# Pacing the GpSimd gathers of the later batch tiles with filler memsets in a DLRM interaction tower

A Trainium2 kernel in raw Bass, reviewed for correctness before it was run.

## The reference

~~~python
import numpy as np
import jax
import jax.numpy as jnp
def _softmax(x, axis=-1):
    return jax.nn.softmax(x, axis=axis)
def _gelu(x):
    return jax.nn.gelu(x, approximate=True)
def _silu(x):
    return jax.nn.silu(x)
def _sigmoid(x):
    return jax.nn.sigmoid(x)
def _layernorm(x, axis=-1, eps=1e-05):
    m = jnp.mean(x, axis=axis, keepdims=True)
    v = jnp.var(x, axis=axis, keepdims=True)
    return (x - m) / jnp.sqrt(v + eps)
def _scatter_add(tgt, idx, src, axis=0):
    return tgt.at[idx].add(src)
def _segment_sum(src, seg, n):
    return jax.ops.segment_sum(src, seg, n)
kernel_name = 'mk_dlrm_tower_d1_rec_r8_e07e4a'
def setup_inputs(seed: int=0):
    np.random.seed(seed)
    _w = jnp.asarray
    def _rec_inputs():
        import jax
        import jax.numpy as jnp
        _tk = jax.random.key(seed)
        dense_ctx = jax.random.normal(jax.random.fold_in(_tk, 190), (512, 16), jnp.float32)
        ids = jnp.stack([jax.random.randint(jax.random.fold_in(_tk, 200 + f), (512,), 0, v, jnp.int32) for f, v in enumerate([1250, 12500, 1250, 1250, 1000, 1000, 1000, 12500, 12500, 125000, 1000, 1250, 12500, 12500, 1000, 1250, 12500, 1250, 1000, 1250, 12500, 12500, 1000, 1000, 1000, 1250, 1250])], axis=1)
        tbl_0 = 0.05 * jax.random.normal(jax.random.fold_in(_tk, 500 + 0), (1250, 128), jnp.float32)
        tbl_1 = 0.05 * jax.random.normal(jax.random.fold_in(_tk, 500 + 1), (12500, 128), jnp.float32)
        tbl_2 = 0.05 * jax.random.normal(jax.random.fold_in(_tk, 500 + 2), (1250, 128), jnp.float32)
        tbl_3 = 0.05 * jax.random.normal(jax.random.fold_in(_tk, 500 + 3), (1250, 128), jnp.float32)
        tbl_4 = 0.05 * jax.random.normal(jax.random.fold_in(_tk, 500 + 4), (1000, 128), jnp.float32)
        tbl_5 = 0.05 * jax.random.normal(jax.random.fold_in(_tk, 500 + 5), (1000, 128), jnp.float32)
        tbl_6 = 0.05 * jax.random.normal(jax.random.fold_in(_tk, 500 + 6), (1000, 128), jnp.float32)
        tbl_7 = 0.05 * jax.random.normal(jax.random.fold_in(_tk, 500 + 7), (12500, 128), jnp.float32)
        tbl_8 = 0.05 * jax.random.normal(jax.random.fold_in(_tk, 500 + 8), (12500, 128), jnp.float32)
        tbl_9 = 0.05 * jax.random.normal(jax.random.fold_in(_tk, 500 + 9), (125000, 128), jnp.float32)
        tbl_10 = 0.05 * jax.random.normal(jax.random.fold_in(_tk, 500 + 10), (1000, 128), jnp.float32)
        tbl_11 = 0.05 * jax.random.normal(jax.random.fold_in(_tk, 500 + 11), (1250, 128), jnp.float32)
        tbl_12 = 0.05 * jax.random.normal(jax.random.fold_in(_tk, 500 + 12), (12500, 128), jnp.float32)
        tbl_13 = 0.05 * jax.random.normal(jax.random.fold_in(_tk, 500 + 13), (12500, 128), jnp.float32)
        tbl_14 = 0.05 * jax.random.normal(jax.random.fold_in(_tk, 500 + 14), (1000, 128), jnp.float32)
        tbl_15 = 0.05 * jax.random.normal(jax.random.fold_in(_tk, 500 + 15), (1250, 128), jnp.float32)
        tbl_16 = 0.05 * jax.random.normal(jax.random.fold_in(_tk, 500 + 16), (12500, 128), jnp.float32)
        tbl_17 = 0.05 * jax.random.normal(jax.random.fold_in(_tk, 500 + 17), (1250, 128), jnp.float32)
        tbl_18 = 0.05 * jax.random.normal(jax.random.fold_in(_tk, 500 + 18), (1000, 128), jnp.float32)
        tbl_19 = 0.05 * jax.random.normal(jax.random.fold_in(_tk, 500 + 19), (1250, 128), jnp.float32)
        tbl_20 = 0.05 * jax.random.normal(jax.random.fold_in(_tk, 500 + 20), (12500, 128), jnp.float32)
        tbl_21 = 0.05 * jax.random.normal(jax.random.fold_in(_tk, 500 + 21), (12500, 128), jnp.float32)
        tbl_22 = 0.05 * jax.random.normal(jax.random.fold_in(_tk, 500 + 22), (1000, 128), jnp.float32)
        tbl_23 = 0.05 * jax.random.normal(jax.random.fold_in(_tk, 500 + 23), (1000, 128), jnp.float32)
        tbl_24 = 0.05 * jax.random.normal(jax.random.fold_in(_tk, 500 + 24), (1000, 128), jnp.float32)
        tbl_25 = 0.05 * jax.random.normal(jax.random.fold_in(_tk, 500 + 25), (1250, 128), jnp.float32)
        tbl_26 = 0.05 * jax.random.normal(jax.random.fold_in(_tk, 500 + 26), (1250, 128), jnp.float32)
        _rk = jax.random.fold_in(_tk, 7)
        W_top1 = 0.0521996 * jax.random.normal(jax.random.fold_in(_tk, 801), (367, 512), jnp.float32)
        W_top2 = 0.0441942 * jax.random.normal(jax.random.fold_in(_tk, 802), (512, 256), jnp.float32)
        W_top3 = 0.0625 * jax.random.normal(jax.random.fold_in(_tk, 803), (256, 1), jnp.float32)
        b_top1 = jnp.zeros((512,), jnp.float32)
        b_top2 = jnp.zeros((256,), jnp.float32)
        return (dense_ctx, ids, tbl_0, tbl_1, tbl_2, tbl_3, tbl_4, tbl_5, tbl_6, tbl_7, tbl_8, tbl_9, tbl_10, tbl_11, tbl_12, tbl_13, tbl_14, tbl_15, tbl_16, tbl_17, tbl_18, tbl_19, tbl_20, tbl_21, tbl_22, tbl_23, tbl_24, tbl_25, tbl_26, W_top1, b_top1, W_top2, b_top2, W_top3)
    dense_ctx, ids, tbl_0, tbl_1, tbl_2, tbl_3, tbl_4, tbl_5, tbl_6, tbl_7, tbl_8, tbl_9, tbl_10, tbl_11, tbl_12, tbl_13, tbl_14, tbl_15, tbl_16, tbl_17, tbl_18, tbl_19, tbl_20, tbl_21, tbl_22, tbl_23, tbl_24, tbl_25, tbl_26, W_top1, b_top1, W_top2, b_top2, W_top3 = _rec_inputs()
    def _L0_rec_setup():
        import jax, jax.numpy as jnp
        import numpy as np
        key = jax.random.key(seed)
        B, F, D = (2048, 27, 128)
        inputs = jax.random.normal(key, (B, F, D), dtype=jnp.float32)
        return {'inputs': inputs, 'num_feas': F}
    _L0_rec_all = _L0_rec_setup()
    _L0_rec_in = {k: v for k, v in _L0_rec_all.items() if k in ()}
    del _L0_rec_all
    return {'dense_ctx': dense_ctx, 'ids': ids, 'tbl_0': tbl_0, 'tbl_1': tbl_1, 'tbl_2': tbl_2, 'tbl_3': tbl_3, 'tbl_4': tbl_4, 'tbl_5': tbl_5, 'tbl_6': tbl_6, 'tbl_7': tbl_7, 'tbl_8': tbl_8, 'tbl_9': tbl_9, 'tbl_10': tbl_10, 'tbl_11': tbl_11, 'tbl_12': tbl_12, 'tbl_13': tbl_13, 'tbl_14': tbl_14, 'tbl_15': tbl_15, 'tbl_16': tbl_16, 'tbl_17': tbl_17, 'tbl_18': tbl_18, 'tbl_19': tbl_19, 'tbl_20': tbl_20, 'tbl_21': tbl_21, 'tbl_22': tbl_22, 'tbl_23': tbl_23, 'tbl_24': tbl_24, 'tbl_25': tbl_25, 'tbl_26': tbl_26, 'W_top1': W_top1, 'b_top1': b_top1, 'W_top2': W_top2, 'b_top2': b_top2, 'W_top3': W_top3}
def reference(dense_ctx, ids, tbl_0, tbl_1, tbl_2, tbl_3, tbl_4, tbl_5, tbl_6, tbl_7, tbl_8, tbl_9, tbl_10, tbl_11, tbl_12, tbl_13, tbl_14, tbl_15, tbl_16, tbl_17, tbl_18, tbl_19, tbl_20, tbl_21, tbl_22, tbl_23, tbl_24, tbl_25, tbl_26, W_top1, b_top1, W_top2, b_top2, W_top3):
    import jax
    import jax.numpy as jnp
    def _L0_rec_ref(inputs, num_feas):
        import jax, jax.numpy as jnp
        import numpy as np
        dot_products = jnp.einsum('bnd,bmd->bnm', inputs, inputs)
        r, c = np.tril_indices(num_feas, k=-1)
        flat_interactions = dot_products[:, c, r]
        return flat_interactions
    e = jnp.stack([tbl_0[ids[:, 0]], tbl_1[ids[:, 1]], tbl_2[ids[:, 2]], tbl_3[ids[:, 3]], tbl_4[ids[:, 4]], tbl_5[ids[:, 5]], tbl_6[ids[:, 6]], tbl_7[ids[:, 7]], tbl_8[ids[:, 8]], tbl_9[ids[:, 9]], tbl_10[ids[:, 10]], tbl_11[ids[:, 11]], tbl_12[ids[:, 12]], tbl_13[ids[:, 13]], tbl_14[ids[:, 14]], tbl_15[ids[:, 15]], tbl_16[ids[:, 16]], tbl_17[ids[:, 17]], tbl_18[ids[:, 18]], tbl_19[ids[:, 19]], tbl_20[ids[:, 20]], tbl_21[ids[:, 21]], tbl_22[ids[:, 22]], tbl_23[ids[:, 23]], tbl_24[ids[:, 24]], tbl_25[ids[:, 25]], tbl_26[ids[:, 26]]], axis=1)
    z = _L0_rec_ref(e, 27)
    z = z.reshape(z.shape[0], -1)
    h = jnp.concatenate([z, dense_ctx], axis=1)
    h = jnp.maximum(h @ W_top1 + b_top1, 0.0)
    h = jnp.maximum(h @ W_top2 + b_top2, 0.0)
    y = h @ W_top3
    return y
_drawn_inputs = setup_inputs
def setup_inputs(seed=0):
    import zlib
    import numpy as np
    out = dict(_drawn_inputs(seed))
    spreads = {'b_top1': (0.0, 0.1), 'b_top2': (0.0, 0.1)}
    factors = {}
    for name, (base, spread) in spreads.items():
        noise = np.random.default_rng([zlib.crc32(name.encode()), seed]).standard_normal(out[name].shape)
        drawn = base * np.exp(spread * noise) if base else spread * noise
        out[name] = jnp.asarray(drawn.astype(out[name].dtype))
    for name, factor in factors.items():
        out[name] = (out[name] * factor).astype(out[name].dtype)
    return out
~~~

## The kernel before

This version passed the check below.

~~~python
import numpy as np
import concourse.bass as bass
from concourse import mybir
from contextlib import ExitStack
B = 512
F = 27
D = 128
ND = 16
H1, H2 = 512, 256
P = 128
T = B // P
SLOT = 32
GS = P // SLOT
GROUPS = P // GS
UNIT = 8
GB = 3
HS = 2
HM = HS * SLOT
HN = HS * F
UNITS = GROUPS // UNIT
BANK = 512
HALF = (F - 1) // 2
MERGED = HALF + 1
TURNED = HALF * SLOT
ROWS = HALF * F + HALF
KC = 3
KL = ROWS - (KC - 1) * P
assert 0 < KL and KL + ND <= P
CR = 125
CA = CR // 16 * 16
ROWS_OH = {4: 1000, 5: 1000, 6: 1000, 10: 1000, 14: 1000, 18: 1000, 22: 1000, 23: 1000, 24: 1000, 0: 1250, 2: 1250,
           3: 1250}
ONEHOT = list(ROWS_OH)
X = len(ONEHOT)
CHS = [r // CR for r in ROWS_OH.values()]
CHM = max(CHS)
KINDS = sorted(set(CHS))
ACT_CS = X * [1]
DVE_CS = [ch - a for ch, a in zip(CHS, ACT_CS)]
NT = 4
GATHERED = [f for f in range(F) if f not in ONEHOT]
NG = len(GATHERED)
ORDER = ONEHOT + GATHERED
TRANS = 4
TG = [(a, min(a + TRANS, NG)) for a in range(0, NG, TRANS)]
NTG = len(TG)
EB = 3
MC = H1 // P
MC2 = H2 // P
WARM = 8
TURN_BUSY = 2
BETWEEN = [0, 1, 1, 0, 1, 1, 0, 1, 1, 0, 2, 1]
EARLY_TR = sum(BETWEEN)
assert len(BETWEEN) == X
def fill_order():
    groups = [("tr", t, g) for t in range(T) for g in range(NTG)]
    order = []
    for n in range(X):
        order.append(("oh", n))
        order += groups[:BETWEEN[n]]
        groups = groups[BETWEEN[n]:]
    return order + groups
def tower(nc, ids, ids_t, dense_t, tbls, w1, w2, cols, pick, y):
    fp32, f32r, i32 = mybir.dt.float32, mybir.dt.float32r, mybir.dt.int32
    ALU = mybir.AluOpType
    ACT = mybir.ActivationFunctionType
    FILLS = fill_order()
    FILL_NO = {w: i for i, w in enumerate(FILLS)}
    EARLY = FILLS[:X + EARLY_TR]
    def bank(i):
        return i % 4 if i < len(EARLY) else i % 2
    def before(i):
        return next((j for j in range(i - 1, -1, -1) if bank(j) == bank(i)), None)
    def taker(i):
        return "act" if i < len(EARLY) or i % 2 else "dve"
    def taken_of(i):
        return sum(taker(j) == taker(i) for j in range(i + 1))
    with ExitStack() as ctx:
        def sb(name, shape, dt=fp32):
            return ctx.enter_context(nc.sbuf_tensor(name, shape, dt))
        def pb(name, shape):
            return ctx.enter_context(nc.psum_tensor(name, shape, fp32))
        def sem(name):
            return ctx.enter_context(nc.semaphore(name))
        ids_sb = sb("ids_sb", [P, T, F], i32)
        ids_bc = sb("ids_bc", [P, NT, B], i32)
        table = sb("table", [CR, NT, CHM * D])
        high = sb("high", [CR, 2, CHM * D], f32r)
        low = sb("low", [CR, 2, CHM * D], f32r)
        onehot = sb("onehot", [CR, 2, CHM, B], f32r)
        row_int = sb("row_int", [P, len(KINDS), CHM], i32)
        row_nos = sb("row_nos", [P, len(KINDS), CHM])
        first = sb("first", [1, 1])
        emb = sb("emb", [P, EB, NG, D])
        embT = sb("embT", [P, T, P, SLOT])
        ident = sb("ident", [P, P])
        prod = sb("prod", [P, 2, GROUPS, MERGED])
        pairs = sb("pairs", [P, 2, TURNED])
        pairsT = sb("pairsT", [P, T, KC, P])
        pick_sb = sb("pick_sb", [P, 3, MERGED], i32)
        w1_sb = sb("w1_sb", [P, KC, H1])
        w2_sb = sb("w2_sb", [P, MC, H2])
        cols_sb = sb("cols_sb", [P, MC + 2 * MC2])
        b1_sb = cols_sb[:, 0:MC]
        b2_sb = cols_sb[:, MC:MC + MC2]
        w3_sb = cols_sb[:, MC + MC2:MC + 2 * MC2]
        h1 = sb("h1", [P, MC, P])
        h2 = sb("h2", [P, MC2, P])
        y_sb = sb("y_sb", [1, B])
        fill = pb("fill", [P, 4, BANK])
        gram_banks = [pb(f"gram{i}", [P, BANK]) for i in range(GB)]
        gram = [g[:, 0:UNIT * HN].rearrange("p (g j) -> p g j", j=HN) for g in gram_banks]
        layer = [fill[:, 2 + i, :] for i in range(2)]
        def sums2(t, m2):
            return (gram_banks[m2] if t == T - 1 else layer[m2])[:, 0:P]
        sums3 = pb("sums3", [1, P])[:]
        ids_in = sem("ids_in")
        idsbc_in = [sem(f"idsbc_in{n}") for n in range(X)]
        table_in = [sem(f"table_in{n}") for n in range(X)]
        pick_in = sem("pick_in")
        w_in = sem("w_in")
        gathered = [[sem(f"gathered{t}_{g}") for g in range(NTG)] for t in range(T)]
        row_made = sem("row_made")
        row_ready = sem("row_ready")
        first_done = sem("first_done")
        ident_zero = sem("ident_zero")
        ident_ready = sem("ident_ready")
        zeros_ready = sem("zeros_ready")
        onehot_v = sem("onehot_v")
        distance_ready = sem("distance_ready")
        onehot_a = sem("onehot_a")
        high_ready = sem("high_ready")
        low_ready = sem("low_ready")
        filled = sem("filled")
        taken_v = sem("taken_v")
        taken_a = sem("taken_a")
        gram_ready = sem("gram_ready")
        prod_a = sem("prod_a")
        merged = sem("merged")
        columns_ready = sem("columns_ready")
        pairs_ready = sem("pairs_ready")
        turned = sem("turned")
        pairsT_a = sem("pairsT_a")
        pairsT_v = sem("pairsT_v")
        layer1_ready = sem("layer1_ready")
        h1_a = sem("h1_a")
        h1_v = sem("h1_v")
        layer2_ready = sem("layer2_ready")
        h2_a = sem("h2_a")
        h2_v = sem("h2_v")
        layer3_ready = sem("layer3_ready")
        y_ready = sem("y_ready")
        y_out = sem("y_out")
        block = ctx.enter_context(nc.Block())
        @block.sync
        def _(sp):
            def load_onehot(n):
                f = ONEHOT[n]
                if n >= NT:
                    sp.wait_ge(filled, FILL_NO[("oh", n - NT)] + 1)
                sp.dma_start(ids_bc[:, n % NT, :], ids_t[f:f + 1, :].broadcast_to([P, B])).then_inc(idsbc_in[n], 16)
                rows = tbls[f].rearrange("(p c) d -> p (c d)", c=CHS[n])
                size = CHS[n] * D
                sp.dma_start(table[0:CA, n % NT, 0:size], rows[0:CA]).then_inc(table_in[n], 16)
                sp.dma_start(table[CA:CR, n % NT, 0:size], rows[CA:CR]).then_inc(table_in[n], 16)
            sp.dma_start(ids_sb[:], ids.rearrange("(t p) f -> p t f", p=P)).then_inc(ids_in, 16)
            for n in range(NT):
                load_onehot(n)
            sp.dma_start(pick_sb[:], pick).then_inc(pick_in, 16)
            for n in range(NT, X):
                load_onehot(n)
            sp.dma_start(w1_sb[:], w1).then_inc(w_in, 16)
            sp.dma_start(w2_sb[:], w2.rearrange("(c p) n -> p c n", p=P)).then_inc(w_in, 16)
            sp.dma_start(cols_sb[:], cols).then_inc(w_in, 16)
            sp.dma_start(pairsT[KL:KL + ND, :, KC - 1, :], dense_t.rearrange("n (t b) -> n t b", t=T)).then_inc(w_in, 16)
            sp.wait_ge(y_ready, T)
            sp.dma_start(y, y_sb[:, :]).then_inc(y_out, 16)
            sp.wait_ge(y_out, 16)
        @block.gpsimd
        def _(pool):
            for k, ch in enumerate(KINDS):
                nc.gpsimd.iota(row_int[:, k, :], pattern=[[1, CHM]], base=0, channel_multiplier=ch).then_inc(row_made, 1)
            nc.gpsimd.memset(ident[:], 0.0).then_inc(ident_zero, 1)
            pool.wait_ge(ident_zero, 1)
            nc.gpsimd.affine_select(out=ident[:], in_=ident[:], compare_op=ALU.not_equal, fill=1.0, base=0,
                                    pattern=[[-1, P]], channel_multiplier=1).then_inc(ident_ready, 1)
            pool.wait_ge(ids_in, 16)
            for t in range(T):
                for g, (a, e) in enumerate(TG):
                    if t >= EB:
                        pool.wait_ge(filled, FILL_NO[("tr", t - EB, g)] + 1)
                    for n in range(a, e):
                        f = GATHERED[n]
                        nc.gpsimd.indirect_dma_start(
                            out=emb[:, t % EB, n, :], out_offset=None, in_=tbls[f],
                            in_offset=bass.IndirectOffsetOnAxis(ap=ids_sb[:, t, f:f + 1], axis=0),
                        ).then_inc(gathered[t][g], 16)
        def row_no(n, c):
            k = KINDS.index(CHS[n])
            return row_nos[0:CR, k, c:c + 1]
        def take_fill(eng, copy, taken, what):
            i = FILL_NO[what]
            eng.wait_ge(filled, i + 1)
            if what[0] == "oh":
                copy(embT[:, :, :, what[1]].rearrange("p t b -> p (t b)"), fill[:, bank(i), :]).then_inc(taken, 1)
            else:
                _, t, g = what
                a, e = TG[g]
                copy(embT[:, t, :, X + a:X + e],
                     fill[:, bank(i), 0:(e - a) * P].rearrange("p (n b) -> p b n", b=P)).then_inc(taken, 1)
        @block.vector
        def _(dve):
            def make_onehot(n):
                if n >= 2:
                    dve.wait_ge(filled, FILL_NO[("oh", n - 2)] + 1)
                dve.wait_ge(idsbc_in[n], 16)
                for c in range(DVE_CS[n]):
                    nc.vector.tensor_scalar(onehot[:, n % 2, c, :], ids_bc[0:CR, n % NT, :], row_no(n, c),
                                            None, ALU.is_equal).then_inc(onehot_v, 1)
                dve.wait_ge(high_ready, 2 * n + 2)
                size = CHS[n] * D
                nc.vector.tensor_tensor(low[:, n % 2, 0:size], table[:, n % NT, 0:size],
                                        high[:, n % 2, 0:size].bitcast(fp32), ALU.subtract).then_inc(low_ready, 1)
            def take_transposes(*groups):
                for t, g in groups:
                    if taker(FILL_NO[("tr", t, g)]) == "dve":
                        take_fill(dve, nc.vector.tensor_copy, taken_v, ("tr", t, g))
            def take_products(t, u):
                i = t * UNITS + u
                dve.wait_ge(prod_a, i + 1)
                for k, col in enumerate((HALF, F, F + HALF)):
                    if k > 0:
                        dve.wait_ge(merged, 3 * i + k)
                    nc.vector.copy_predicated(prod[:, t % 2, u * UNIT:(u + 1) * UNIT, :],
                                              pick_sb[:, k, :].unsqueeze(1).broadcast_to([P, UNIT, MERGED]),
                                              gram[i % GB][:, :, col:col + MERGED]).then_inc(merged, 1)
            def turn(t):
                dve.wait_ge(merged, 3 * UNITS * (t + 1))
                if t >= 2:
                    dve.wait_ge(turned, t - 1)
                by_column = prod[:, t % 2, :, :].rearrange("p g c -> p c g")
                nc.vector.transpose(pairs[:, t % 2, :].rearrange("p (i c) -> p c i", c=HALF),
                                    by_column[:, 0:HALF, :]).then_inc(columns_ready, 1)
                dve.wait_ge(columns_ready, t + 1)
                nc.vector.transpose(pairs[:, t % 2, HALF * F:HALF * F + SLOT],
                                    by_column[:, HALF, :]).then_inc(pairs_ready, 1)
            def take_turned(t):
                dve.wait_ge(turned, t + 1)
                nc.vector.tensor_copy(pairsT[0:KL, t, KC - 1, :], layer[1][0:KL, 0:P]).then_inc(pairsT_v, 1)
            def take_layer1(t):
                dve.wait_ge(layer1_ready, 2 * t + 2)
                if t > 0:
                    dve.wait_ge(layer2_ready, 2 * t)
                for m in (2, 3):
                    nc.vector.tensor_scalar(h1[:, m, :], layer[1][:, (m - 2) * P:(m - 1) * P], b1_sb[:, m:m + 1],
                                            0.0, ALU.add, ALU.max).then_inc(h1_v, 1)
            def take_layer2(t):
                dve.wait_ge(layer2_ready, 2 * t + 2)
                if t > 0:
                    dve.wait_ge(layer3_ready, t)
                nc.vector.tensor_scalar(h2[:, 1, :], sums2(t, 1), b2_sb[:, 1:2], 0.0, ALU.add,
                                        ALU.max).then_inc(h2_v, 1)
            def take_layer3(t):
                dve.wait_ge(layer3_ready, t + 1)
                nc.vector.tensor_copy(y_sb[:, t * P:(t + 1) * P].rearrange("o (g s) -> o s g", s=GS),
                                      sums3.rearrange("o (s g) -> o s g", s=GS)).then_inc(y_ready, 1)
            nc.vector.memset(embT[:, :, :, F:SLOT].rearrange("p t b s -> p (t b) s"), 0.0).then_inc(zeros_ready, 1)
            dve.wait_ge(row_made, len(KINDS))
            nc.vector.tensor_copy(row_nos[:], row_int[:]).then_inc(row_ready, 1)
            dve.wait_ge(row_ready, 1)
            for n in range(X):
                make_onehot(n)
            dve.wait_ge(pick_in, 16)
            dve.wait_ge(zeros_ready, 1)
            for u in range(UNITS):
                take_products(0, u)
            turn(0)
            for u in range(UNITS):
                take_products(1, u)
            take_turned(0)
            turn(1)
            dve.wait_ge(w_in, 64)
            take_layer1(0)
            take_transposes((2, 1))
            take_layer2(0)
            take_transposes((2, 2))
            take_layer3(0)
            take_turned(1)
            take_layer1(1)
            take_transposes((2, 3))
            take_layer2(1)
            take_layer3(1)
            for u in range(UNITS):
                take_products(2, u)
            turn(2)
            take_transposes((3, 0))
            take_turned(2)
            take_layer1(2)
            take_transposes((3, 1))
            take_layer2(2)
            take_transposes((3, 2))
            take_layer3(2)
            take_transposes((3, 3))
            for u in range(UNITS):
                take_products(3, u)
            turn(3)
            take_turned(3)
            take_layer1(3)
            take_layer2(3)
            take_layer3(3)
        @block.scalar
        def _(act):
            def take_transposes(*groups):
                for t, g in groups:
                    if taker(FILL_NO[("tr", t, g)]) == "act":
                        take_fill(act, nc.scalar.copy, taken_a, ("tr", t, g))
            def take_products(t, u):
                i = t * UNITS + u
                act.wait_ge(gram_ready, i + 1)
                if t >= 2 and u == 0:
                    act.wait_ge(pairs_ready, t - 1)
                nc.scalar.copy(prod[:, t % 2, u * UNIT:(u + 1) * UNIT, :],
                               gram[i % GB][:, :, 0:MERGED]).then_inc(prod_a, 1)
            def take_turned(t):
                act.wait_ge(turned, t + 1)
                nc.scalar.copy(pairsT[:, t, 0:2, :],
                               layer[0][:, 0:2 * P].rearrange("p (k b) -> p k b", k=2)).then_inc(pairsT_a, 1)
            def take_layer1(t):
                act.wait_ge(layer1_ready, 2 * t + 1)
                if t > 0:
                    act.wait_ge(layer2_ready, 2 * t)
                for m in (0, 1):
                    nc.scalar.activation(h1[:, m, :], layer[0][:, m * P:(m + 1) * P], ACT.Relu,
                                         bias=b1_sb[:, m:m + 1]).then_inc(h1_a, 1)
            def take_layer2(t):
                act.wait_ge(layer2_ready, 2 * t + 1)
                if t > 0:
                    act.wait_ge(layer3_ready, t)
                nc.scalar.activation(h2[:, 0, :], sums2(t, 0), ACT.Relu, bias=b2_sb[:, 0:1]).then_inc(h2_a, 1)
            def onehot_chunk(n):
                if n >= 2:
                    act.wait_ge(filled, FILL_NO[("oh", n - 2)] + 1)
                act.wait_ge(idsbc_in[n], 16)
                for c in range(DVE_CS[n], CHS[n]):
                    nc.scalar.activation(onehot[:, n % 2, c, :], ids_bc[0:CR, n % NT, :], ACT.Abs, bias=row_no(n, c),
                                         scale=-1.0).then_inc(distance_ready, 1)
                for c in range(DVE_CS[n], CHS[n]):
                    act.wait_ge(distance_ready, sum(ACT_CS[:n]) + c - DVE_CS[n] + 1)
                    chunk = onehot[:, n % 2, c, :]
                    nc.scalar.activation(chunk, chunk.bitcast(fp32), ACT.Relu, bias=1.0,
                                         scale=-1.0).then_inc(onehot_a, 1)
            def round_table(n):
                act.wait_ge(table_in[n], 32)
                if n >= 2:
                    act.wait_ge(filled, FILL_NO[("oh", n - 2)] + 1)
                half = CHS[n] * D // 2
                for a in (0, half):
                    nc.scalar.copy(high[:, n % 2, a:a + half], table[:, n % NT, a:a + half]).then_inc(high_ready, 1)
            act.wait_ge(row_ready, 1)
            nc.scalar.activation(first[:], row_nos[0:1, 0, 0:1], ACT.Abs).then_inc(first_done, 1)
            onehot_chunk(0)
            round_table(0)
            onehot_chunk(1)
            round_table(1)
            act.wait_ge(zeros_ready, 1)
            for what in EARLY:
                take_fill(act, nc.scalar.copy, taken_a, what)
                if what[0] == "oh" and what[1] + 2 < X:
                    round_table(what[1] + 2)
                    onehot_chunk(what[1] + 2)
            for u in range(UNITS):
                take_products(0, u)
            for u in range(UNITS):
                take_products(1, u)
            take_turned(0)
            act.wait_ge(w_in, 64)
            take_layer1(0)
            take_transposes((2, 1))
            take_layer2(0)
            take_transposes((2, 2))
            take_turned(1)
            take_layer1(1)
            take_transposes((2, 3))
            take_layer2(1)
            for u in range(UNITS):
                take_products(2, u)
            take_transposes((3, 0))
            take_turned(2)
            take_layer1(2)
            take_transposes((3, 1))
            take_layer2(2)
            take_transposes((3, 2))
            take_transposes((3, 3))
            for u in range(UNITS):
                take_products(3, u)
            take_turned(3)
            take_layer1(3)
            take_layer2(3)
        @block.tensor
        def _(pe):
            def bank_free(i):
                j = before(i)
                if j is not None:
                    pe.wait_ge(taken_v if taker(j) == "dve" else taken_a, taken_of(j))
            def one_hot(n):
                i = FILL_NO[("oh", n)]
                bank_free(i)
                ch = CHS[n]
                for c in range(ch):
                    if c % (ch // 2) == 0:
                        pe.wait_ge(high_ready, 2 * n + 1 + c // (ch // 2))
                    if c >= DVE_CS[n]:
                        pe.wait_ge(onehot_a, sum(ACT_CS[:n]) + c - DVE_CS[n] + 1)
                    else:
                        pe.wait_ge(onehot_v, sum(DVE_CS[:n]) + c + 1)
                    nc.tensor.matmul(fill[:, bank(i), :], high[:, n % 2, c * D:(c + 1) * D], onehot[:, n % 2, c, :],
                                     start=(c == 0), stop=False)
                pe.wait_ge(low_ready, n + 1)
                for c in range(ch):
                    last = nc.tensor.matmul(fill[:, bank(i), :], low[:, n % 2, c * D:(c + 1) * D],
                                            onehot[:, n % 2, c, :], start=False, stop=(c == ch - 1))
                last.then_inc(filled, 1)
            def transposes(t, g):
                i = FILL_NO[("tr", t, g)]
                bank_free(i)
                a, e = TG[g]
                pe.wait_ge(gathered[t][g], 16 * (e - a))
                for n in range(a, e):
                    last = nc.tensor.transpose(fill[:, bank(i), (n - a) * P:(n - a + 1) * P], emb[:, t % EB, n, :],
                                               ident[:])
                last.then_inc(filled, 1)
            def products(t, u):
                i = t * UNITS + u
                if u == 0:
                    last_fill = max(FILL_NO[("tr", t, NTG - 1)], FILL_NO[("oh", X - 1)])
                    for j in (last_fill - 1, last_fill):
                        pe.wait_ge(taken_v if taker(j) == "dve" else taken_a, taken_of(j))
                if i >= GB:
                    pe.wait_ge(merged, 3 * (i - GB + 1))
                for g in range(UNIT):
                    for h in range(GS // HS):
                        b = (u * UNIT + g) * GS + HS * h
                        pair = embT[:, t, b:b + HS, :]
                        last = nc.tensor.matmul(gram[i % GB][HM * h:HM * (h + 1), g, :],
                                                pair.rearrange("p b s -> p (b s)"), pair[:, :, 0:F],
                                                start=True, stop=True)
                last.then_inc(gram_ready, 1)
            def turn(t):
                pe.wait_ge(pairs_ready, t + 1)
                if t == 0:
                    pe.wait_ge(taken_a, len(EARLY))
                else:
                    pe.wait_ge(h2_a, t)
                    pe.wait_ge(h2_v, t)
                for k in range(KC):
                    rows = KL if k == KC - 1 else P
                    last = nc.tensor.transpose(layer[k // 2][0:rows, k % 2 * P:(k % 2 + 1) * P],
                                               pairs[:, t % 2, k * P:k * P + rows], ident[:])
                last.then_inc(turned, 1)
            def layer1(t, ms):
                pe.wait_ge(pairsT_a, t + 1)
                pe.wait_ge(pairsT_v, t + 1)
                for m in ms:
                    for k in range(KC):
                        rows = KL + ND if k == KC - 1 else P
                        last = nc.tensor.matmul(layer[m // 2][:, m % 2 * P:(m % 2 + 1) * P],
                                                w1_sb[0:rows, k, m * P:(m + 1) * P], pairsT[0:rows, t, k, :],
                                                start=(k == 0), stop=(k == KC - 1))
                last.then_inc(layer1_ready, 1)
            def layer2(t):
                if t == T - 1:
                    for m in range(MC):
                        pe.wait_ge(h1_a if m < 2 else h1_v, 2 * t + m % 2 + 1)
                        for m2 in range(MC2):
                            last = nc.tensor.matmul(sums2(t, m2), w2_sb[:, m, m2 * P:(m2 + 1) * P], h1[:, m, :],
                                                    start=(m == 0), stop=(m == MC - 1))
                            if m == MC - 1:
                                last.then_inc(layer2_ready, 1)
                    return
                for m2 in range(MC2):
                    if m2 == 1:
                        pe.wait_ge(h1_v, 2 * t + 2)
                    for m in range(MC):
                        pe.wait_ge(h1_a if m < 2 else h1_v, 2 * t + (2 if m2 == 0 and m < 2 else m % 2 + 1))
                        last = nc.tensor.matmul(sums2(t, m2), w2_sb[:, m, m2 * P:(m2 + 1) * P], h1[:, m, :],
                                                start=(m == 0), stop=(m == MC - 1))
                    last.then_inc(layer2_ready, 1)
            def layer3(t):
                pe.wait_ge(h2_v, t + 1)
                pe.wait_ge(h2_a, t + 1)
                if t > 0:
                    pe.wait_ge(y_ready, t)
                for m2 in range(MC2):
                    last = nc.tensor.matmul(sums3, w3_sb[:, m2:m2 + 1], h2[:, m2, :],
                                            start=(m2 == 0), stop=(m2 == MC2 - 1))
                last.then_inc(layer3_ready, 1)
            def keep_busy(b, count):
                for _ in range(count):
                    nc.tensor.matmul(fill[:, b, :].rearrange("p (r c) -> p r c", r=4), ident[:],
                                     ident[:].unsqueeze(1).broadcast_to([P, 4, P]), start=True, stop=True)
            pe.wait_ge(ident_ready, 1)
            keep_busy(3, WARM)
            for what in EARLY:
                if what[0] == "oh":
                    one_hot(what[1])
                else:
                    transposes(what[1], what[2])
            pe.wait_ge(zeros_ready, 1)
            for u in range(UNITS):
                products(0, u)
            for u in range(UNITS):
                products(1, u)
            turn(0)
            pe.wait_ge(w_in, 64)
            layer1(0, (0, 1))
            layer1(0, (2, 3))
            transposes(2, 1)
            layer2(0)
            transposes(2, 2)
            layer3(0)
            turn(1)
            layer1(1, (0, 1))
            layer1(1, (2, 3))
            transposes(2, 3)
            layer2(1)
            layer3(1)
            for u in range(UNITS):
                products(2, u)
            transposes(3, 0)
            turn(2)
            layer1(2, (0, 1))
            layer1(2, (2, 3))
            transposes(3, 1)
            layer2(2)
            transposes(3, 2)
            layer3(2)
            transposes(3, 3)
            for u in range(UNITS):
                products(3, u)
            keep_busy(0, TURN_BUSY)
            turn(3)
            layer1(3, (0, 1))
            layer1(3, (2, 3))
            layer2(3)
            layer3(3)
def kernel(**inputs):
    import concourse.bacc as bacc
    from concourse.bass_utils import run_bass_kernel_spmd as run
    nc = bacc.Bacc("TRN2", target_bir_lowering=False, num_devices=1)
    arrays = {}
    def give(name, a):
        a = np.ascontiguousarray(a)
        arrays[name] = a
        return nc.dram_tensor(name, a.shape, mybir.dt.from_np(a.dtype), kind="ExternalInput").ap()
    w_top1 = np.asarray(inputs["W_top1"])
    w1 = np.zeros((KC * P, H1), w_top1.dtype)
    pick = np.zeros((GS, SLOT, 3, MERGED), np.int32)
    pick[1::HS, :, 1] = 1
    for j in range(F):
        c = j if j < HALF else j - HALF
        for i in ((j + r) % F for r in range(1, HALF + 1)):
            hi, lo = max(ORDER[i], ORDER[j]), min(ORDER[i], ORDER[j])
            w1[HALF * F + i if c == HALF else HALF * i + c] = w_top1[hi * (hi - 1) // 2 + lo]
            pick[0::HS, i, 0, c] = j >= HALF
            pick[1::HS, i, 2, c] = j >= HALF
    w1[ROWS:ROWS + ND] = w_top1[F * (F - 1) // 2:]
    w1 = w1.reshape(KC, P, H1).transpose(1, 0, 2)
    ids = give("ids_dram", inputs["ids"])
    ids_t = give("ids_t_dram", np.asarray(inputs["ids"]).T)
    dense = np.asarray(inputs["dense_ctx"]).T.reshape(ND, T, GROUPS, GS).transpose(0, 1, 3, 2)
    dense_t = give("dense_t_dram", dense.reshape(ND, B))
    tbls = [give(f"tbl_{f}_dram", inputs[f"tbl_{f}"]) for f in range(F)]
    w1 = give("w1_dram", w1)
    w2 = give("w2_dram", inputs["W_top2"])
    columns = [np.asarray(inputs[n]).reshape(-1, P) for n in ("b_top1", "b_top2", "W_top3")]
    cols = give("cols_dram", np.concatenate(columns).T)
    pick = give("pick_dram", pick.reshape(P, 3, MERGED))
    y = nc.dram_tensor("y_dram", (B, 1), mybir.dt.float32, kind="ExternalOutput").ap()
    tower(nc, ids, ids_t, dense_t, tbls, w1, w2, cols, pick, y.rearrange("b o -> o b"))
    r = run(nc, [arrays], core_ids=[0])
    return r.results[0]["y_dram"]
~~~

## The change

The change spaces out the embedding gathers that GpSimd issues for batch tiles 2 and 3, most of which are not needed until late in the kernel. After each such gather GpSimd clears a small scratch tile, `pause`, so the next descriptor generation starts a little later. The one-hot table loads on the sync queue then share the DMA engines with fewer early gathers. No result depends on the scratch tile.

~~~diff
--- before.py
+++ after.py
@@ -48,8 +48,9 @@
 MC = H1 // P
 MC2 = H2 // P
 WARM = 8
 TURN_BUSY = 2
+PAUSE = 128
 BETWEEN = [0, 1, 1, 0, 1, 1, 0, 1, 1, 0, 2, 1]
 EARLY_TR = sum(BETWEEN)
 assert len(BETWEEN) == X
 def fill_order():
@@ -90,8 +91,9 @@
         onehot = sb("onehot", [CR, 2, CHM, B], f32r)
         row_int = sb("row_int", [P, len(KINDS), CHM], i32)
         row_nos = sb("row_nos", [P, len(KINDS), CHM])
         first = sb("first", [1, 1])
+        pause = sb("pause", [P, PAUSE])
         emb = sb("emb", [P, EB, NG, D])
         embT = sb("embT", [P, T, P, SLOT])
         ident = sb("ident", [P, P])
         prod = sb("prod", [P, 2, GROUPS, MERGED])
@@ -119,8 +121,9 @@
         table_in = [sem(f"table_in{n}") for n in range(X)]
         pick_in = sem("pick_in")
         w_in = sem("w_in")
         gathered = [[sem(f"gathered{t}_{g}") for g in range(NTG)] for t in range(T)]
+        paused = sem("paused")
         row_made = sem("row_made")
         row_ready = sem("row_ready")
         first_done = sem("first_done")
         ident_zero = sem("ident_zero")
@@ -194,8 +197,10 @@
                         nc.gpsimd.indirect_dma_start(
                             out=emb[:, t % EB, n, :], out_offset=None, in_=tbls[f],
                             in_offset=bass.IndirectOffsetOnAxis(ap=ids_sb[:, t, f:f + 1], axis=0),
                         ).then_inc(gathered[t][g], 16)
+                        if t >= 2:
+                            nc.gpsimd.memset(pause[:], 0.0).then_inc(paused, 1)
         def row_no(n, c):
             k = KINDS.index(CHS[n])
             return row_nos[0:CR, k, c:c + 1]
         def take_fill(eng, copy, taken, what):
~~~

## The check

The check is the build for the chip, then a run in the instruction-level simulator with its race detector on. The run must end, and the outputs must be finite and agree with the reference within bounds. The ways it can end:

A. it passes
B. a data race: two accesses to the same memory (SBUF, PSUM or DRAM) that nothing orders, a PSUM bank conflict among them
C. a semaphore race: a wait that different increments can meet, or an increment or clear that is not ordered with a wait and can change what the wait sees
D. deadlock or hang: instructions wait on each other for ever, whether the build finds the cycle, the simulator stops, or the run times out
E. NaN or inf turns up in an output or on the way
F. wrong values: finite, but they differ from the reference by more than the check allows
G. a read of memory that was never written or still holds another tile's data, or an access out of bounds
H. the build refuses the kernel: no space, an operand or instruction that the hardware rules do not allow, or a check of the builder such as low-precision accumulation
I. the chip stops the program with an error

## The review, before the run

The change adds one SBUF tensor, one semaphore and one GpSimd instruction under `if t >= 2:`. Everything else is the version that passed.

**Trip count.** `F` is 27 and `X` is 12, so `NG` is 15. The memset runs after every gather of t = 2 and t = 3, which makes 30 memsets. All write the same bytes, `pause[:]`, 128 partitions by 512 bytes.

**Who orders the 30 writes (least trusted place).** The line is `nc.gpsimd.memset(pause[:], 0.0).then_inc(paused, 1)`. No `wait_ge(paused, ...)` exists on any engine.
- Between two memsets GpSimd only issues an indirect DMA. At t = 3 it also runs `pool.wait_ge(filled, FILL_NO[("tr", t - EB, g)] + 1)`.
- `filled` comes from PE, and PE never waits on `paused`, so no path leads from one memset's completion to the next memset's start. At t = 2 there is no wait at all, because `t >= EB` is false.
- Memset k and memset k+1 are therefore a write-after-write pair on one engine, ordered by program order alone. The Trainium skill's GPSIMD Engine Reference says that completion gates only what waits on the semaphore and does not hold back the next Pool instruction.

On silicon this looks harmless: each Q7 core rewrites its own 16 partitions with the same zero. A race detector working from accesses and semaphores sees neither point.

The older code guards such pairs on one engine. In DVE's `turn`, the first transpose writes all 416 columns of `pairs` and the second rewrites columns 351 to 382. The dedicated `dve.wait_ge(columns_ready, t + 1)` stands between them. The second and third of the three `copy_predicated` writes to `prod` wait on `merged`. On GpSimd itself, `pool.wait_ge(ident_zero, 1)` separates the memset of `ident` from the `affine_select`, though that pair also has a read. The unguarded same-place rewrites in the old code are PE's matmuls and `keep_busy`, which complete in order. The new memsets have no such precedent.

**Semaphore use.** `paused` ends at 30 and nobody waits on it or clears it, so no wait can be met by the wrong increment. `first_done` is already an unwaited semaphore. The total is 75 semaphores.

**Deadlock.** The memset waits for nothing and no engine waits for it. Gathers for t = 2 and 3 only become later. `gathered[t][g]` still gets 16 per gather, matching `16 * (e - a)`. PE's fill of ("tr", 2, 0) may come later, but its gathers need no PE progress.

**Reuse of `emb`.** The t = 3 gathers still wait for the t = 0 fills. Safe.

**SBUF space.** Summing the tensors per partition gives about 208,412 bytes before and 208,924 after. The largest are `embT` 65,536, `onehot` 40,960, `emb` 23,040 and `table` 20,480. About 212,992 bytes are usable, leaving roughly 4 KB before padding. It fits, though the margin is thin.

**Operands.** The memset is fp32 into SBUF on GpSimd, the same form as the one for `ident`. No PSUM is touched.

**Uninitialised reads and numerics.** `pause` is never read, and no data path changes. Later gathers can alter timing but no value.

**VectorE sharing.** The memsets may contend with two-port DVE operations for the shared SBUF ports. That costs time only.

The outcome rests on whether the detector accepts program order on GpSimd as ordering two overlapping writes. The guard on `columns_ready` suggests it does not.

Chances: A 33%, B 61%, C 1%, D 1%, E 0.5%, F 0.5%, G 0.5%, H 2%, I 0.5%.

Forecast: B

## The result

The version failed with a data race.

~~~text
RaceCondition: Single-core race (core 0)
WRITE(pause) without proper synchronization with prior op WRITE(pause) which is Pool instruction #41, but this WRITE is only synchronized with Pool instructions through #8.
Prior Instruction I-208 :  PL Memset out=[dt.float32@pause_set:[[128, 128], [1, 128]]] mode=Const constant=0  update:S[paused]++1
Current Instruction I-212 :  PL Memset out=[dt.float32@pause_set:[[128, 128], [1, 128]]] mode=Const constant=0  update:S[paused]++1
~~~

## The repair

A later version passed the same check. Against the failing version:

~~~diff
--- before.py
+++ after.py
@@ -49,7 +49,8 @@
 MC2 = H2 // P
 WARM = 8
 TURN_BUSY = 2
-PAUSE = 128
+PAUSE_FROM = 10
+PAUSE = 256
 BETWEEN = [0, 1, 1, 0, 1, 1, 0, 1, 1, 0, 2, 1]
 EARLY_TR = sum(BETWEEN)
 assert len(BETWEEN) == X
@@ -92,7 +93,6 @@
         row_int = sb("row_int", [P, len(KINDS), CHM], i32)
         row_nos = sb("row_nos", [P, len(KINDS), CHM])
         first = sb("first", [1, 1])
-        pause = sb("pause", [P, PAUSE])
         emb = sb("emb", [P, EB, NG, D])
         embT = sb("embT", [P, T, P, SLOT])
         ident = sb("ident", [P, P])
@@ -198,8 +198,11 @@
                             out=emb[:, t % EB, n, :], out_offset=None, in_=tbls[f],
                             in_offset=bass.IndirectOffsetOnAxis(ap=ids_sb[:, t, f:f + 1], axis=0),
                         ).then_inc(gathered[t][g], 16)
-                        if t >= 2:
-                            nc.gpsimd.memset(pause[:], 0.0).then_inc(paused, 1)
+                        late = (t - 2) * NG + n - PAUSE_FROM
+                        if late == 0:
+                            pool.wait_ge(filled, FILL_NO[("oh", X - 1)] + 1)
+                        if late >= 0:
+                            nc.gpsimd.memset(onehot[:, late % 2, late // 2, 0:PAUSE].bitcast(fp32), 0.0).then_inc(paused, 1)
         def row_no(n, c):
             k = KINDS.index(CHS[n])
             return row_nos[0:CR, k, c:c + 1]
~~~

## Which parts matter

Each of these was run through the same check:

- only the part of the repair at lines 52 to 52 (from `PAUSE = 128`) of the failing version: failed with a data race, as before
- the repair without its part at lines 95 to 95 (from `pause = sb("pause", [P, PAUSE])`) of the failing version: passed the check

## Why

The fault is one instruction that writes one scratch tile many times with nothing between the writes. In the failing version GpSimd runs `nc.gpsimd.memset(pause[:], 0.0).then_inc(paused, 1)` after every gather with `t >= 2`. `NG` is 15, so that is 30 memsets. Each covers the whole of `pause`, and the message prints the same pattern for both writes, `pause_set:[[128, 128], [1, 128]]`.

For the detector, a second GpSimd write to the same bytes must be ordered after the completion of the first. The memset does increment `paused`, but no line waits on `paused`, so that completion is announced and never used.

Between two memsets of t = 2, GpSimd only issues an indirect DMA. That DMA writes `emb` and increments `gathered[t][g]`, and GpSimd does not wait on it. The wait on `filled` is guarded by `t >= EB`, which is false there.

The message says the same thing. The later write needs Pool instruction #41 to have completed, but is "only synchronized with Pool instructions through #8". Before the gathers, GpSimd's only wait on its own work is `pool.wait_ge(ident_zero, 1)`. The bound #8 fits that wait. The tool's numbering is not shown, so the match is not proved, nor is it shown which two of the 30 memsets are I-208 and I-212.

The change that removes the race is the new target, `onehot[:, late % 2, late // 2, 0:PAUSE]`. With `PAUSE_FROM = 10`, `late` runs from 0 to 2 * 15 - 10 - 1 = 19 where a memset is issued. The pair (`late % 2`, `late // 2`) then names each of the 2 × 10 chunk slots once, since `CHM` is 10. No two memsets share a byte, so no pair is left to order. This cures the race rather than hiding it.

Borrowing `onehot` brings a need of its own, because DVE and ACT write it and PE reads it. `pool.wait_ge(filled, FILL_NO[("oh", X - 1)] + 1)` meets that need once, at `late == 0`. Eleven one-hot fills and 8 transposes come before the last one-hot fill, so its index is 19 and the wait is for 20. PE reaches that count only after its last one-hot matmul, and it waited on `onehot_v` or `onehot_a` for every chunk. The 8 transposes use tiles 0 and 1, whose gathers were issued earlier, so the wait closes no cycle.

The runs of parts separate the rest:
- The constants alone failed as before. A larger `PAUSE` and an unused `PAUSE_FROM` do not touch the race.
- The repair that keeps the allocation of `pause` passed. Deleting that tensor is tidying, since an unused tile cannot race.

The new target and the new wait were not run apart. By the code, the target removes the reported pair and the wait protects the borrowed buffer. The size 256 in place of 128 is also not isolated; the slots would be disjoint at either size.

A smaller repair that keeps `pause` would have GpSimd wait on `paused` for the count so far before each further memset (not run).

## On a chip

Harm on a chip is unlikely: by the Trainium skill's GPSIMD Engine Reference, each core works through its own 16 partitions and starts the next instruction only when its share of the last is done, so each core rewrites its own bytes with the same zero, and by the code nothing reads `pause`. Here, in effect, only the checker objects; no chip run is shown.

## The review in hindsight

The review forecast B and named the kind of pair that the tool reported. The deciding step was to ask what orders memset k before memset k+1, and to find that "No `wait_ge(paused, ...)` exists on any engine" and that the `filled` wait is skipped at t = 2.

The second useful step was to read the passing code for the detector's rule. The guard `dve.wait_ge(columns_ready, t + 1)` between two overlapping writes on DVE is hard to explain if program order on one engine were enough.

That evidence was stronger than the 33% left on a pass. By the review's own words, what stayed open was whether the detector accepts program order on GpSimd, and there the old code's one guarded pair also has a read.

The judgement that `pause` fits in SBUF is borne out: the repair with `pause` still allocated, at the larger `PAUSE` of 256, was built and passed.

## What to carry to other kernels

When a change adds an instruction only for delay, check its output like any other: ask what orders each further write to the same bytes after the earlier write's completion, even on one engine and with the same value. Program order on GpSimd did not count here, while PE's repeated matmuls in `keep_busy` passed without a wait. A `then_inc` that nobody waits on orders nothing. A scratch write can instead take bytes that no other such write uses; if they are borrowed from a live buffer, that buffer's last readers and writers must first be waited for.
